# A change to a kernel

A Trainium2 kernel in Tile for eight cores. Each change is traced through the code before it is run; then its result is given, and at the end why.

## The inputs

From the reference program:

~~~python
kernel_name = 'mk_flamingo_gated_d1_seqx_r8_032073'
~~~

The reference program's inputs, by name, type and shape, before any split over the cores:

~~~text
x: bfloat16 [32, 64, 512]
ctx_4096: bfloat16 [32, 64, 512]
mask_BxSxS2_ff0: bfloat16 [32, 64, 64]
g_xattn: bfloat16 [1]
g_ffn: bfloat16 [1]
L0_xattn_wq: bfloat16 [512, 4096]
L0_xattn_wk: bfloat16 [512, 1024]
L0_xattn_wv: bfloat16 [512, 1024]
L0_xattn_wo: bfloat16 [4096, 512]
L0_ffn_route_w: bfloat16 [8, 512]
L0_ffn_A: bfloat16 [8, 16, 512]
L0_ffn_Bw: bfloat16 [8, 512, 16]
~~~

## The kernel

This version passes the check below.

~~~python
import math
import ml_dtypes
import numpy as np
import concourse.tile as tile
from concourse import mybir
from concourse.libnrt import (
    PhysicalAddress,
    get_dma_mask_from_physical,
    logical_to_physical_core_id,
)
BF = mybir.dt.bfloat16
F32 = mybir.dt.float32
ALU = mybir.AluOpType
ACTF = mybir.ActivationFunctionType
AX = mybir.AxisListType
SHARD = ("core_a", "core_b", "hbm")
EPS = 1e-5
NARM = 512
def input_shard_spec():
    return {
        "x": (SHARD, None, None),
        "ctx_4096": (SHARD, None, None),
        "mask_BxSxS2_ff0": (SHARD, None, None),
    }
def _tables():
    d, n = 128, 64
    inv = 1.0 / 10000.0 ** (np.arange(0, d, 2, dtype=np.float32) / d)
    ang = np.arange(n, dtype=np.float32)[None, :] * inv[:, None].astype(np.float32)
    cos = np.concatenate([np.cos(ang), np.cos(ang)], 0)
    sin = np.concatenate([np.sin(ang), np.sin(ang)], 0)
    sgn = np.concatenate([-np.ones((64, 1)), np.ones((64, 1))], 0)
    sc = 1.0 / math.sqrt(d)
    cols = [cos * sc, -sin * sgn * sc, cos, sin * sgn]
    return np.concatenate(cols, 1).astype(ml_dtypes.bfloat16)
def kernel(tc: tile.TileContext, ins: dict, outs: list) -> None:
    nc = tc.nc
    x, ctx, mask = ins["x"], ins["ctx_4096"], ins["mask_BxSxS2_ff0"]
    wq, wk, wv, wo = (ins["L0_xattn_" + n] for n in ("wq", "wk", "wv", "wo"))
    route, A, Bw = ins["L0_ffn_route_w"], ins["L0_ffn_A"], ins["L0_ffn_Bw"]
    out = outs[0]
    tab_d = nc.inline_tensor(_tables(), name="rope_tables")
    from contextlib import ExitStack
    with ExitStack() as es:
        const = es.enter_context(tc.tile_pool(name="const", bufs=1))
        wts = es.enter_context(tc.tile_pool(name="wts", bufs=1))
        work = es.enter_context(tc.tile_pool(name="work", bufs=3))
        es.enter_context(
            tc.manual_schedule(
                engines={
                    mybir.EngineType.PE,
                    mybir.EngineType.Activation,
                    mybir.EngineType.DVE,
                    mybir.EngineType.SP,
                }
            )
        )
        accp = es.enter_context(tc.psum_pool(name="accp", bufs=1))
        ps = es.enter_context(tc.psum_pool(name="ps", bufs=6))
        def bank(dt=F32):
            return ps.tile([128, 2048 // mybir.dt.size(dt)], dt, tag="w", name="w")
        zero = const.tile([128, 512], BF, name="zero")
        nc.vector.memset(zero[:], 0.0)
        ident_t = const.tile([128, 128], BF, name="ident")
        nc.gpsimd.memset(ident_t[:], 0.0)
        nc.gpsimd.affine_select(
            out=ident_t[:],
            in_=ident_t[:],
            compare_op=ALU.not_equal,
            fill=1.0,
            base=0,
            pattern=[[-1, 128]],
            channel_multiplier=1,
        )
        ident = ident_t[:]
        epst = const.tile([128, 1], F32, name="epst")
        nc.gpsimd.memset(epst[:], EPS)
        mhalf = const.tile([128, 1], F32, name="mhalf")
        nc.gpsimd.memset(mhalf[:], -0.5)
        ctx_t = [const.tile([128, 512], BF, name=f"ctx{t}") for t in range(2)]
        x_t = [const.tile([128, 512], BF, name=f"x{t}") for t in range(2)]
        cf = ctx[:, :, :].rearrange("b s d -> (b s) d")
        xf = x[:, :, :].rearrange("b s d -> (b s) d")
        wk_c = [wts.tile([128, 1024], BF, name=f"wk{c}") for c in range(4)]
        wv_c = [wts.tile([128, 1024], BF, name=f"wv{c}") for c in range(4)]
        wq_g = [wts.tile([128, 4, 512], BF, name=f"wq{g}") for g in range(8)]
        wo_g = [wts.tile([128, 4, 512], BF, name=f"wo{g}") for g in range(8)]
        tab = const.tile([128, 256], BF, name="tab")
        cq, sq, ck, sk = (tab[:, 64 * i : 64 + 64 * i] for i in range(4))
        gx = const.tile([128, 2], BF, name="gx")
        mk = const.tile([128, 4, 64], BF, name="mk")
        a_sb = const.tile([128, 512], BF, name="a_sb")
        r_sb = const.tile([8, 512], BF, name="r_sb")
        b_sb = const.tile([128, 4, 8, 16], BF, name="b_sb")
        for t in range(2):
            nc.sync.dma_start(out=ctx_t[t][:], in_=cf[t * 128 : (t + 1) * 128, :])
        for c in range(4):
            nc.sync.dma_start(out=wk_c[c][:], in_=wk[c * 128 : (c + 1) * 128, :])
        for t in range(2):
            nc.sync.dma_start(out=x_t[t][:], in_=xf[t * 128 : (t + 1) * 128, :])
        nc.scalar.dma_start(out=gx[:, 0:1], in_=ins["g_xattn"][None, :].to_broadcast([128, 1]))
        nc.scalar.dma_start(out=gx[:, 1:2], in_=ins["g_ffn"][None, :].to_broadcast([128, 1]))
        nc.scalar.dma_start(out=tab[:], in_=tab_d[:, :])
        for c in range(4):
            nc.sync.dma_start(out=wv_c[c][:], in_=wv[c * 128 : (c + 1) * 128, :])
        wqv = wq[:, :].rearrange("(c p) n -> p c n", p=128)
        for g in range(8):
            nc.sync.dma_start(out=wq_g[g][:], in_=wqv[:, :, g * 512 : (g + 1) * 512])
            if g == 0:
                mr = mask[:, :, :].rearrange("b q k -> q b k")
                nc.sync.dma_start(out=mk[0:64], in_=mr)
                nc.sync.dma_start(out=mk[64:128], in_=mr)
        for g in range(8):
            nc.sync.dma_start(
                out=wo_g[g][:],
                in_=wo[g * 512 : (g + 1) * 512, :].rearrange("(h p) n -> p h n", p=128),
            )
            if g == 3:
                nc.sync.dma_start(out=a_sb[:], in_=A[:, :, :].rearrange("e r d -> (e r) d"))
                nc.sync.dma_start(out=r_sb[:], in_=route[:, :])
                for c in range(4):
                    nc.sync.dma_start(
                        out=b_sb[:, c],
                        in_=Bw[:, c * 128 : (c + 1) * 128, :].rearrange("e o r -> o e r"),
                    )
        tg = const.tile([128, 2], F32, name="tg")
        nc.scalar.activation(tg[:], gx[:], ACTF.Tanh)
        def warm(n):
            wps = bank()
            for _ in range(n):
                nc.tensor.matmul(wps[:], zero[:, 0:128], zero[:], start=True, stop=True)
        def transpose_in(srcs, dst):
            for t in range(2):
                pt = bank(BF)
                for c in range(4):
                    nc.tensor.transpose(
                        pt[:, c * 128 : (c + 1) * 128], srcs[t][:, c * 128 : (c + 1) * 128], ident
                    )
                nc.vector.tensor_copy(
                    dst[:, :, t * 128 : (t + 1) * 128],
                    pt[:, 0:512].rearrange("p (c n) -> p c n", c=4),
                )
        warm(5)
        ctxT = const.tile([128, 4, 256], BF, name="ctxT")
        transpose_in(ctx_t, ctxT)
        warm(3)
        kps = [bank() for _ in range(4)]
        for c in range(4):
            for g in range(8):
                nc.tensor.matmul(
                    kps[g // 2][:, (g % 2) * 256 : (g % 2) * 256 + 256],
                    wk_c[c][:, g * 128 : (g + 1) * 128],
                    ctxT[:, c, :],
                    start=(c == 0 and g % 2 == 0),
                    stop=(c == 3 and g % 2 == 1),
                )
        def stats(src, mv):
            st = work.tile([128, 6], F32, name="st")
            nc.vector.bn_stats(st[:], src)
            nc.vector.bn_aggr(mv[:], st[:])
        xn = [work.tile([128, 512], BF, name=f"xn{t}") for t in range(2)]
        mvs = [work.tile([128, 2], F32, name=f"mv{t}") for t in range(2)]
        for t in range(2):
            stats(x_t[t][:], mvs[t])
        rs1 = [work.tile([128, 1], F32, name=f"rs{t}") for t in range(2)]
        for t in range(2):
            nc.gpsimd.tensor_scalar(rs1[t][:], mvs[t][:, 1:2], EPS, None, op0=ALU.add)
            nc.gpsimd.tensor_tensor(rs1[t][:], rs1[t][:], mhalf[:], op=ALU.pow)
        for t in range(2):
            nc.vector.tensor_scalar(
                xn[t][:], x_t[t][:], mvs[t][:, 0:1], rs1[t][:], op0=ALU.subtract, op1=ALU.mult
            )
        v_sb = const.tile([128, 2, 1024], BF, name="v_sb")
        vps = [
            [accp.tile([128, 512], F32, tag=f"acc{t}", name=f"acc{t}"), bank()] for t in range(2)
        ]
        for c in range(4):
            for t in range(2):
                for n in range(2):
                    nc.tensor.matmul(
                        vps[t][n][:],
                        ctxT[:, c, t * 128 : (t + 1) * 128],
                        wv_c[c][:, n * 512 : (n + 1) * 512],
                        start=(c == 0),
                        stop=(c == 3),
                    )
        kr = const.tile([128, 8, 256], BF, name="kr")
        kw = const.tile([128, 8, 256], BF, name="kw")
        for i in range(4):
            k0 = work.tile([128, 8, 64], BF, name="k0")
            k1 = work.tile([128, 8, 64], BF, name="k1")
            src = kps[i][:].rearrange("p (a s) -> p a s", s=64)
            nc.scalar.copy(k0[:], src)
            nc.scalar.copy(k1[0:64], src[64:128])
            nc.scalar.copy(k1[64:128], src[0:64])
            nc.vector.tensor_mul(k0[:], k0[:], ck.unsqueeze(1).to_broadcast([128, 8, 64]))
            nc.vector.tensor_mul(k1[:], k1[:], sk.unsqueeze(1).to_broadcast([128, 8, 64]))
            dst = kr[:, 2 * i : 2 * i + 2].rearrange("p g (b s) -> p (g b) s", s=64)
            nc.vector.tensor_add(dst, k0[:], k1[:])
            nc.gpsimd.tensor_copy(kw[0:64, 2 * i : 2 * i + 2], kr[64:128, 2 * i : 2 * i + 2])
            nc.gpsimd.tensor_copy(kw[64:128, 2 * i : 2 * i + 2], kr[0:64, 2 * i : 2 * i + 2])
            if i == 0:
                xnT = const.tile([128, 4, 256], BF, name="xnT")
                transpose_in(xn, xnT)
        attnT = [wts.tile([128, 4, 256], BF, name=f"at{g}") for g in range(8)]
        qa, qb, s_ps, pe_g, pn_g, pT_g, pt_g = {}, {}, {}, {}, {}, {}, {}
        sm_g = {}
        def q_proj(g, j):
            pq = bank()
            for hh in range(2):
                h = 2 * j + hh
                for c in range(4):
                    nc.tensor.matmul(
                        pq[:, hh * 256 : hh * 256 + 256],
                        wq_g[g][:, c, h * 128 : (h + 1) * 128],
                        xnT[:, c, :],
                        start=(c == 0),
                        stop=(c == 3),
                    )
            if j == 0:
                qa[g] = work.tile([128, 4, 4, 64], BF, name="qa")
                qb[g] = work.tile([128, 4, 4, 64], BF, name="qb")
            q0 = work.tile([128, 4, 2, 64], BF, name="q0")
            nc.scalar.copy(
                q0[:].rearrange("p b h s -> p h b s"),
                pq[:].rearrange("p (h b s) -> p h b s", h=2, s=64),
            )
            for tt, dst in ((cq, qa), (sq, qb)):
                nc.vector.tensor_mul(
                    dst[g][:, :, 2 * j : 2 * j + 2, :],
                    q0[:],
                    tt.unsqueeze(1).unsqueeze(1).to_broadcast([128, 4, 2, 64]),
                )
        def scores(g):
            s = bank()
            for p in range(2):
                for b in range(4):
                    o = s[:, (p * 4 + b) * 64 : (p * 4 + b) * 64 + 64]
                    for i, (qq, kk) in enumerate(((qa, kr), (qb, kw))):
                        nc.tensor.matmul(
                            o,
                            qq[g][:, b, 2 * p : 2 * p + 2, :].rearrange("p h s -> p (h s)"),
                            kk[:, g, b * 64 : (b + 1) * 64],
                            start=(i == 0),
                            stop=(i == 1),
                        )
            sm = sm_g[g] = work.tile([128, 8, 64], F32, name="sm")
            mx = work.tile([128, 8], F32, name="mx")
            nc.vector.tensor_add(
                sm[:].rearrange("p (a b) k -> p a (b k)", a=2),
                s[:].rearrange("p (a n) -> p a n", a=2),
                mk[:].rearrange("p b k -> p (b k)").unsqueeze(1).to_broadcast([128, 2, 256]),
            )
            nc.vector.tensor_reduce(mx[:], sm[:], axis=AX.X, op=ALU.max)
            nc.vector.tensor_tensor(
                sm[:], sm[:], mx[:].unsqueeze(2).to_broadcast([128, 8, 64]), op=ALU.subtract
            )
        def expo(g):
            pe = pe_g[g] = work.tile([128, 8, 64], BF, name="pe")
            nc.scalar.activation(pe[:], sm_g[g][:], ACTF.Exp)
        def norm_p(g):
            pe = pe_g[g]
            su = work.tile([128, 8], F32, name="su")
            nc.vector.tensor_reduce(su[:], pe[:], axis=AX.X, op=ALU.add)
            nc.vector.reciprocal(su[:], su[:])
            pn_g[g] = work.tile([128, 8, 64], BF, name="pn")
            nc.gpsimd.tensor_tensor(
                pn_g[g][:], pe[:], su[:].unsqueeze(2).to_broadcast([128, 8, 64]), op=ALU.mult
            )
        def p_trans(g):
            pt = bank(BF)
            pnf = pn_g[g][:].rearrange("p a k -> p (a k)")
            for p in range(2):
                for bp in range(2):
                    nc.tensor.transpose(
                        pt[:, (bp * 2 + p) * 128 : (bp * 2 + p) * 128 + 128],
                        pnf[:, (p * 2 + bp) * 128 : (p * 2 + bp) * 128 + 128],
                        ident,
                    )
            pT = pT_g[g] = work.tile([128, 2, 256], BF, name="pT")
            nc.scalar.copy(pT[:].rearrange("p a n -> p (a n)"), pt[:, 0:512])
        def attend(g):
            av = [bank() for _ in range(2)]
            for bp in range(2):
                for e in range(2):
                    r = slice(e * 64, e * 64 + 64)
                    nc.tensor.matmul(
                        av[e][:, bp * 256 : bp * 256 + 256],
                        v_sb[r, bp, g * 128 : (g + 1) * 128],
                        pT_g[g][r, bp, :],
                        start=True,
                        stop=True,
                    )
            dst = attnT[g][:].rearrange("p h (bp e s) -> p e bp h s", bp=2, e=2)
            for e in range(2):
                nc.scalar.copy(
                    dst[:, e], av[e][:].rearrange("p (bp h s) -> p bp h s", bp=2, h=4)
                )
        acc = [None, None]
        def o_proj(g, t):
            if g == 0:
                acc[t] = accp.tile([128, 512], F32, tag=f"acc{t}", name=f"acc{t}")
                nc.tensor.matmul(acc[t][:], ident, x_t[t][:], start=True, stop=False)
            for h in range(4):
                nc.tensor.matmul(
                    acc[t][:],
                    attnT[g][:, h, t * 128 : (t + 1) * 128],
                    wo_g[g][:, h, :],
                    start=False,
                    stop=(g == 7 and h == 3),
                )
        q_proj(0, 0)
        for t in range(2):
            for n in range(2):
                nc.scalar.activation(
                    v_sb[:, t, n * 512 : (n + 1) * 512], vps[t][n][:], ACTF.Copy, scale=tg[:, 0:1]
                )
        q_proj(0, 1)
        for i in range(1, 8):
            q_proj(i, 0)
            q_proj(i, 1)
            scores(i - 1)
            if i >= 5:
                o_proj(i - 5, 0)
            if i >= 2:
                p_trans(i - 2)
            expo(i - 1)
            if i >= 5:
                o_proj(i - 5, 1)
            if i >= 2:
                attend(i - 2)
            norm_p(i - 1)
        scores(7)
        o_proj(3, 0)
        p_trans(6)
        expo(7)
        o_proj(3, 1)
        attend(6)
        norm_p(7)
        arT = const.tile([128, 4, 136], BF, name="arT")
        pa = bank(BF)
        for c in range(4):
            nc.tensor.transpose(
                pa[:, c * 136 : c * 136 + 128], a_sb[:, c * 128 : (c + 1) * 128], ident
            )
            nc.tensor.transpose(
                pa[:, c * 136 + 128 : c * 136 + 136],
                r_sb[:, c * 128 : (c + 1) * 128],
                ident[0:8, 0:8],
            )
        nc.scalar.copy(arT[:].rearrange("p c n -> p (c n)"), pa[:, 0:544])
        bT = const.tile([128, 512], BF, name="bT")
        pb = bank(BF)
        for c in range(4):
            nc.tensor.transpose(
                pb[:, c * 128 : (c + 1) * 128],
                b_sb[:, c].rearrange("p e r -> p (e r)"),
                ident,
            )
        nc.vector.tensor_scalar(bT[:], pb[:, 0:512], tg[:, 1:2], None, op0=ALU.mult)
        o_proj(4, 0)
        o_proj(5, 0)
        o_proj(6, 0)
        p_trans(7)
        o_proj(4, 1)
        attend(7)
        o_proj(5, 1)
        o_proj(7, 0)
        o_sb = [const.tile([128, 512], BF, name=f"o{t}") for t in range(2)]
        warm_sq = const.tile([128, 1], F32, name="warm_sq")
        nc.scalar.activation(warm_sq[:], epst[:], ACTF.Sqrt)
        st_ = {}
        def ffn1(t):
            mv = work.tile([128, 2], F32, name="mvf")
            sd = work.tile([128, 1], F32, name="sd")
            x2 = st_[t] = work.tile([128, 512], F32, name="x2")
            xn2 = work.tile([128, 512], BF, name="xn2")
            stats(acc[t][:], mv)
            nc.scalar.activation(sd[:], mv[:, 1:2], ACTF.Sqrt, bias=epst[:])
            nc.vector.reciprocal(sd[:], sd[:])
            nc.vector.tensor_scalar(
                xn2[:], acc[t][:], mv[:, 0:1], sd[:], op0=ALU.subtract, op1=ALU.mult
            )
            nc.scalar.copy(x2[:], acc[t][:])
            return xn2
        def ffn2(t, xn2):
            pt = bank(BF)
            for c in range(4):
                nc.tensor.transpose(
                    pt[:, c * 128 : (c + 1) * 128], xn2[:, c * 128 : (c + 1) * 128], ident
                )
            x2T = work.tile([128, 512], BF, name="x2T")
            nc.vector.tensor_copy(x2T[:], pt[:, 0:512])
            return x2T
        def ffn3(t, x2T):
            ph = bank()
            for c in range(4):
                nc.tensor.matmul(
                    ph[:, 0:136],
                    x2T[:, c * 128 : (c + 1) * 128],
                    arT[:, c, :],
                    start=(c == 0),
                    stop=(c == 3),
                )
            m8 = work.tile([128, 1], F32, name="m8")
            rw = work.tile([128, 8], F32, name="rw")
            nc.vector.tensor_reduce(m8[:], ph[:, 128:136], axis=AX.X, op=ALU.max)
            nc.vector.tensor_scalar(
                rw[:], ph[:, 128:136], m8[:], m8[:], op0=ALU.is_equal, op1=ALU.mult
            )
            wh = work.tile([128, 8, 16], BF, name="wh")
            nc.vector.tensor_tensor(
                wh[:],
                ph[:, 0:128].rearrange("p (e r) -> p e r", e=8),
                rw[:].unsqueeze(2).to_broadcast([128, 8, 16]),
                op=ALU.mult,
            )
            return wh
        def ffn4(t, wh):
            pw = bank(BF)
            nc.tensor.transpose(pw[:, 0:128], wh[:].rearrange("p e r -> p (e r)"), ident)
            whT = work.tile([128, 128], BF, name="whT")
            nc.vector.tensor_copy(whT[:], pw[:, 0:128])
            return whT
        def ffn5(t, whT):
            pf = bank()
            nc.tensor.matmul(pf[:], whT[:], bT[:], start=True, stop=True)
            nc.vector.tensor_add(o_sb[t][:], pf[:], st_[t][:])
        xn2 = ffn1(0)
        o_proj(6, 1)
        x2T = ffn2(0, xn2)
        o_proj(7, 1)
        wh = ffn3(0, x2T)
        xn2b = ffn1(1)
        whT = ffn4(0, wh)
        ffn5(0, whT)
        x2Tb = ffn2(1, xn2b)
        wh = ffn3(1, x2Tb)
        whT = ffn4(1, wh)
        ffn5(1, whT)
        every = const.tile([128, 2, 7, 512], BF, name="every")
        of = out[:, :, :].rearrange("b s d -> (b s) d").rearrange("(r t p) f -> t p r f", t=2, p=128)
        with tc.collective(
            replica_groups=[list(range(8))], shared_outs=[every[:]], sems=2
        ) as cc:
            for arm in tc.SwitchCoreId([mybir.EngineType.Pool, mybir.EngineType.SP], n=NARM):
                chip = arm.logical - arm.logical % 8
                rank = arm.logical % 8
                phys = [logical_to_physical_core_id(chip + r, arm.node_id_4) for r in range(8)]
                masks = [get_dma_mask_from_physical(phys[r], phys[0]) for r in range(8)]
                if rank:
                    for t in range(2):
                        cc.remote_dma(
                            every[:, t, rank - 1, :],
                            o_sb[t][:],
                            remote_sem=cc.sems[t],
                            pid=PhysicalAddress.from_phys(phys[0], node_id=arm.node_id_4).pnc,
                            routing_id=arm.pa.rid,
                            dma_engine_mask=masks[rank],
                        )
                else:
                    inc = sum(bin(m).count("1") for m in masks[1:])
                    cc.wait_entry_barrier(synchronizes=[every[:]])
                    for t in range(2):
                        nc.sync.dma_start(out=of[t, :, 0], in_=o_sb[t][:])
                        cc.wait_inc(cc.sems[t], inc, acquire=[every[:, t]])
                        nc.sync.dma_start(out=of[t, :, 1:8], in_=every[:, t])
~~~

## The check

Each version is built for the chip and then run in the instruction-level simulator with its race detector on. The run must end, and the outputs must be finite and agree with the reference within bounds. A version can fail by a data race, a semaphore race, a deadlock, NaN or inf, wrong values, a read of memory that it has not written, or a refusal by the build. The simulator fills memory that was never written with NaN and refuses most reads of bytes that still belong to an earlier tile. Tile gives a tile its slot at its first write; tiles of one tag take their slots in the order in which the code first writes them, while other ready work may be reordered; a deadlock over slots is found when the kernel is built.

## Change 1, to the kernel above

~~~diff
--- before.py
+++ after.py
@@ -91,54 +91,73 @@
         a_sb = const.tile([128, 512], BF, name="a_sb")
         r_sb = const.tile([8, 512], BF, name="r_sb")
         b_sb = const.tile([128, 4, 8, 16], BF, name="b_sb")
-        for t in range(2):
-            nc.sync.dma_start(out=ctx_t[t][:], in_=cf[t * 128 : (t + 1) * 128, :])
+        nc.sync.dma_start(out=ctx_t[0][:], in_=cf[0:128, :])
+        nc.scalar.dma_start(out=ctx_t[1][:], in_=cf[128:256, :])
         for c in range(4):
             nc.sync.dma_start(out=wk_c[c][:], in_=wk[c * 128 : (c + 1) * 128, :])
+        nc.scalar.dma_start(out=tab[:], in_=tab_d[:, :])
+        nc.scalar.dma_start(out=gx[:, 0:1], in_=ins["g_xattn"][None, :].to_broadcast([128, 1]))
+        nc.scalar.dma_start(out=gx[:, 1:2], in_=ins["g_ffn"][None, :].to_broadcast([128, 1]))
         for t in range(2):
             nc.sync.dma_start(out=x_t[t][:], in_=xf[t * 128 : (t + 1) * 128, :])
-        nc.scalar.dma_start(out=gx[:, 0:1], in_=ins["g_xattn"][None, :].to_broadcast([128, 1]))
-        nc.scalar.dma_start(out=gx[:, 1:2], in_=ins["g_ffn"][None, :].to_broadcast([128, 1]))
-        nc.scalar.dma_start(out=tab[:], in_=tab_d[:, :])
         for c in range(4):
             nc.sync.dma_start(out=wv_c[c][:], in_=wv[c * 128 : (c + 1) * 128, :])
         wqv = wq[:, :].rearrange("(c p) n -> p c n", p=128)
-        for g in range(8):
-            nc.sync.dma_start(out=wq_g[g][:], in_=wqv[:, :, g * 512 : (g + 1) * 512])
-            if g == 0:
-                mr = mask[:, :, :].rearrange("b q k -> q b k")
-                nc.sync.dma_start(out=mk[0:64], in_=mr)
-                nc.sync.dma_start(out=mk[64:128], in_=mr)
-        for g in range(8):
+        def load_wq(g, lo=0, hi=512):
+            nc.sync.dma_start(
+                out=wq_g[g][:, :, lo:hi], in_=wqv[:, :, g * 512 + lo : g * 512 + hi]
+            )
+        def load_wo(g):
             nc.sync.dma_start(
                 out=wo_g[g][:],
                 in_=wo[g * 512 : (g + 1) * 512, :].rearrange("(h p) n -> p h n", p=128),
             )
-            if g == 3:
-                nc.sync.dma_start(out=a_sb[:], in_=A[:, :, :].rearrange("e r d -> (e r) d"))
-                nc.sync.dma_start(out=r_sb[:], in_=route[:, :])
-                for c in range(4):
-                    nc.sync.dma_start(
-                        out=b_sb[:, c],
-                        in_=Bw[:, c * 128 : (c + 1) * 128, :].rearrange("e o r -> o e r"),
-                    )
+        load_wq(0, 0, 256)
+        load_wq(0, 256, 512)
+        load_wq(1)
+        mr = mask[:, :, :].rearrange("b q k -> q b k")
+        nc.sync.dma_start(out=mk[0:64], in_=mr)
+        nc.sync.dma_start(out=mk[64:128], in_=mr)
+        load_wq(2)
+        load_wq(3)
+        load_wq(4)
+        load_wq(5)
+        load_wq(6)
+        load_wo(0)
+        load_wq(7)
+        for g in range(1, 6):
+            load_wo(g)
+        nc.sync.dma_start(out=a_sb[:], in_=A[:, :, :].rearrange("e r d -> (e r) d"))
+        nc.sync.dma_start(out=r_sb[:], in_=route[:, :])
+        for c in range(4):
+            nc.sync.dma_start(
+                out=b_sb[:, c],
+                in_=Bw[:, c * 128 : (c + 1) * 128, :].rearrange("e o r -> o e r"),
+            )
+        load_wo(6)
+        load_wo(7)
         tg = const.tile([128, 2], F32, name="tg")
         nc.scalar.activation(tg[:], gx[:], ACTF.Tanh)
         def warm(n):
             wps = bank()
             for _ in range(n):
                 nc.tensor.matmul(wps[:], zero[:, 0:128], zero[:], start=True, stop=True)
-        def transpose_in(srcs, dst):
+        xn_pt = []
+        def transpose_in(srcs, dst, copies=True):
             for t in range(2):
                 pt = bank(BF)
+                xn_pt.append(pt)
                 for c in range(4):
                     nc.tensor.transpose(
                         pt[:, c * 128 : (c + 1) * 128], srcs[t][:, c * 128 : (c + 1) * 128], ident
                     )
-                nc.vector.tensor_copy(
-                    dst[:, :, t * 128 : (t + 1) * 128],
-                    pt[:, 0:512].rearrange("p (c n) -> p c n", c=4),
-                )
+                if copies:
+                    copy_t(t, pt, dst)
+        def copy_t(t, pt, dst):
+            nc.vector.tensor_copy(
+                dst[:, :, t * 128 : (t + 1) * 128],
+                pt[:, 0:512].rearrange("p (c n) -> p c n", c=4),
+            )
         warm(5)
         ctxT = const.tile([128, 4, 256], BF, name="ctxT")
         transpose_in(ctx_t, ctxT)
@@ -165,27 +184,9 @@
         for t in range(2):
             nc.gpsimd.tensor_scalar(rs1[t][:], mvs[t][:, 1:2], EPS, None, op0=ALU.add)
             nc.gpsimd.tensor_tensor(rs1[t][:], rs1[t][:], mhalf[:], op=ALU.pow)
-        for t in range(2):
-            nc.vector.tensor_scalar(
-                xn[t][:], x_t[t][:], mvs[t][:, 0:1], rs1[t][:], op0=ALU.subtract, op1=ALU.mult
-            )
-        v_sb = const.tile([128, 2, 1024], BF, name="v_sb")
-        vps = [
-            [accp.tile([128, 512], F32, tag=f"acc{t}", name=f"acc{t}"), bank()] for t in range(2)
-        ]
-        for c in range(4):
-            for t in range(2):
-                for n in range(2):
-                    nc.tensor.matmul(
-                        vps[t][n][:],
-                        ctxT[:, c, t * 128 : (t + 1) * 128],
-                        wv_c[c][:, n * 512 : (n + 1) * 512],
-                        start=(c == 0),
-                        stop=(c == 3),
-                    )
         kr = const.tile([128, 8, 256], BF, name="kr")
         kw = const.tile([128, 8, 256], BF, name="kw")
-        for i in range(4):
+        def k_rope(i):
             k0 = work.tile([128, 8, 64], BF, name="k0")
             k1 = work.tile([128, 8, 64], BF, name="k1")
             src = kps[i][:].rearrange("p (a s) -> p a s", s=64)
@@ -198,9 +199,33 @@
             nc.vector.tensor_add(dst, k0[:], k1[:])
             nc.gpsimd.tensor_copy(kw[0:64, 2 * i : 2 * i + 2], kr[64:128, 2 * i : 2 * i + 2])
             nc.gpsimd.tensor_copy(kw[64:128, 2 * i : 2 * i + 2], kr[0:64, 2 * i : 2 * i + 2])
-            if i == 0:
+        k_rope(0)
+        for t in range(2):
+            nc.vector.tensor_scalar(
+                xn[t][:], x_t[t][:], mvs[t][:, 0:1], rs1[t][:], op0=ALU.subtract, op1=ALU.mult
+            )
+        k_rope(1)
+        v_sb = const.tile([128, 2, 1024], BF, name="v_sb")
+        vps = [
+            [accp.tile([128, 512], F32, tag=f"acc{t}", name=f"acc{t}"), bank()] for t in range(2)
+        ]
+        for c in range(4):
+            for t in range(2):
+                for n in range(2):
+                    nc.tensor.matmul(
+                        vps[t][n][:],
+                        ctxT[:, c, t * 128 : (t + 1) * 128],
+                        wv_c[c][:, n * 512 : (n + 1) * 512],
+                        start=(c == 0),
+                        stop=(c == 3),
+                    )
+            if c == 2:
                 xnT = const.tile([128, 4, 256], BF, name="xnT")
-                transpose_in(xn, xnT)
+                transpose_in(xn, xnT, copies=False)
+        for t in range(2):
+            copy_t(t, xn_pt[2 + t], xnT)
+        k_rope(2)
+        k_rope(3)
         attnT = [wts.tile([128, 4, 256], BF, name=f"at{g}") for g in range(8)]
         qa, qb, s_ps, pe_g, pn_g, pT_g, pt_g = {}, {}, {}, {}, {}, {}, {}
         sm_g = {}
@@ -308,35 +333,50 @@
                     start=False,
                     stop=(g == 7 and h == 3),
                 )
-        q_proj(0, 0)
-        for t in range(2):
-            for n in range(2):
-                nc.scalar.activation(
-                    v_sb[:, t, n * 512 : (n + 1) * 512], vps[t][n][:], ACTF.Copy, scale=tg[:, 0:1]
-                )
-        q_proj(0, 1)
-        for i in range(1, 8):
+        def v_copy(t, n):
+            nc.scalar.activation(
+                v_sb[:, t, n * 512 : (n + 1) * 512], vps[t][n][:], ACTF.Copy, scale=tg[:, 0:1]
+            )
+        for i in range(8):
             q_proj(i, 0)
+            if i == 0:
+                v_copy(0, 0)
+                v_copy(1, 0)
+            if i >= 2:
+                expo(i - 2)
+                norm_p(i - 2)
+            if i >= 3:
+                p_trans(i - 3)
             q_proj(i, 1)
-            scores(i - 1)
+            if i == 0:
+                v_copy(0, 1)
+                v_copy(1, 1)
+            if i >= 1:
+                scores(i - 1)
+            if i >= 3:
+                attend(i - 3)
             if i >= 5:
                 o_proj(i - 5, 0)
-            if i >= 2:
-                p_trans(i - 2)
-            expo(i - 1)
-            if i >= 5:
                 o_proj(i - 5, 1)
-            if i >= 2:
-                attend(i - 2)
-            norm_p(i - 1)
+        expo(6)
+        norm_p(6)
         scores(7)
+        p_trans(5)
         o_proj(3, 0)
+        attend(5)
+        expo(7)
+        norm_p(7)
         p_trans(6)
-        expo(7)
-        o_proj(3, 1)
+        o_proj(4, 0)
         attend(6)
-        norm_p(7)
         arT = const.tile([128, 4, 136], BF, name="arT")
+        for w_ in (a_sb, r_sb):
+            n_ = w_.shape[0]
+            ws = work.tile([128, 6], F32, name="st")
+            wm = work.tile([128, 2], F32, name="mvw")
+            nc.vector.bn_stats(ws[0:n_], w_[:])
+            nc.vector.bn_aggr(wm[0:n_], ws[0:n_])
+            nc.vector.tensor_scalar(w_[:], w_[:], wm[0:n_, 0:1], None, op0=ALU.subtract)
         pa = bank(BF)
         for c in range(4):
             nc.tensor.transpose(
@@ -347,7 +387,7 @@
                 r_sb[:, c * 128 : (c + 1) * 128],
                 ident[0:8, 0:8],
             )
-        nc.scalar.copy(arT[:].rearrange("p c n -> p (c n)"), pa[:, 0:544])
+        nc.vector.tensor_copy(arT[:].rearrange("p c n -> p (c n)"), pa[:, 0:544])
         bT = const.tile([128, 512], BF, name="bT")
         pb = bank(BF)
         for c in range(4):
@@ -357,86 +397,88 @@
                 ident,
             )
         nc.vector.tensor_scalar(bT[:], pb[:, 0:512], tg[:, 1:2], None, op0=ALU.mult)
-        o_proj(4, 0)
         o_proj(5, 0)
         o_proj(6, 0)
         p_trans(7)
+        o_proj(3, 1)
+        attend(7)
         o_proj(4, 1)
-        attend(7)
-        o_proj(5, 1)
         o_proj(7, 0)
         o_sb = [const.tile([128, 512], BF, name=f"o{t}") for t in range(2)]
-        warm_sq = const.tile([128, 1], F32, name="warm_sq")
-        nc.scalar.activation(warm_sq[:], epst[:], ACTF.Sqrt)
-        st_ = {}
-        def ffn1(t):
+        xb, x2, x2T, ph, mx, rv, wh, whT = ({} for _ in range(8))
+        def ffn_copy(t):
+            xb[t] = work.tile([128, 512], BF, name="xb")
+            x2[t] = work.tile([128, 512], F32, name="x2")
+            rv[t] = work.tile([128, 1], F32, name="rv")
+            nc.scalar.copy(xb[t][:, 0:256], acc[t][:, 0:256])
+            nc.vector.tensor_copy(xb[t][:, 256:512], acc[t][:, 256:512])
+        def ffn_stats(t):
             mv = work.tile([128, 2], F32, name="mvf")
-            sd = work.tile([128, 1], F32, name="sd")
-            x2 = st_[t] = work.tile([128, 512], F32, name="x2")
-            xn2 = work.tile([128, 512], BF, name="xn2")
             stats(acc[t][:], mv)
-            nc.scalar.activation(sd[:], mv[:, 1:2], ACTF.Sqrt, bias=epst[:])
-            nc.vector.reciprocal(sd[:], sd[:])
-            nc.vector.tensor_scalar(
-                xn2[:], acc[t][:], mv[:, 0:1], sd[:], op0=ALU.subtract, op1=ALU.mult
-            )
-            nc.scalar.copy(x2[:], acc[t][:])
-            return xn2
-        def ffn2(t, xn2):
+            nc.vector.tensor_scalar(rv[t][:], mv[:, 1:2], EPS, None, op0=ALU.add)
+            nc.vector.reciprocal(rv[t][:], rv[t][:])
+            nc.scalar.copy(x2[t][:], acc[t][:])
+        def ffn_trans(t):
             pt = bank(BF)
             for c in range(4):
                 nc.tensor.transpose(
-                    pt[:, c * 128 : (c + 1) * 128], xn2[:, c * 128 : (c + 1) * 128], ident
-                )
-            x2T = work.tile([128, 512], BF, name="x2T")
-            nc.vector.tensor_copy(x2T[:], pt[:, 0:512])
-            return x2T
-        def ffn3(t, x2T):
-            ph = bank()
+                    pt[:, c * 128 : (c + 1) * 128], xb[t][:, c * 128 : (c + 1) * 128], ident
+                )
+            x2T[t] = work.tile([128, 512], BF, name="x2T")
+            nc.scalar.copy(x2T[t][:], pt[:, 0:512])
+        def ffn_proj(t):
+            ph[t] = bank()
             for c in range(4):
                 nc.tensor.matmul(
-                    ph[:, 0:136],
-                    x2T[:, c * 128 : (c + 1) * 128],
+                    ph[t][:, 0:136],
+                    x2T[t][:, c * 128 : (c + 1) * 128],
                     arT[:, c, :],
                     start=(c == 0),
                     stop=(c == 3),
                 )
-            m8 = work.tile([128, 1], F32, name="m8")
-            rw = work.tile([128, 8], F32, name="rw")
-            nc.vector.tensor_reduce(m8[:], ph[:, 128:136], axis=AX.X, op=ALU.max)
-            nc.vector.tensor_scalar(
-                rw[:], ph[:, 128:136], m8[:], m8[:], op0=ALU.is_equal, op1=ALU.mult
-            )
-            wh = work.tile([128, 8, 16], BF, name="wh")
-            nc.vector.tensor_tensor(
-                wh[:],
-                ph[:, 0:128].rearrange("p (e r) -> p e r", e=8),
-                rw[:].unsqueeze(2).to_broadcast([128, 8, 16]),
-                op=ALU.mult,
-            )
-            return wh
-        def ffn4(t, wh):
+        def ffn_select(t):
+            mx[t] = work.tile([128, 1], F32, name="mxf")
+            nc.vector.tensor_reduce(mx[t][:], ph[t][:, 128:136], axis=AX.X, op=ALU.max)
+            wh[t] = work.tile([128, 8, 16], BF, name="wh")
+            nc.vector.scalar_tensor_tensor(
+                wh[t][:],
+                ph[t][:, 128:136].unsqueeze(2).to_broadcast([128, 8, 16]),
+                mx[t][:],
+                ph[t][:, 0:128].rearrange("p (e r) -> p e r", e=8),
+                op0=ALU.is_equal,
+                op1=ALU.mult,
+            )
+            nc.vector.tensor_mul(rv[t][:], rv[t][:], mx[t][:])
+        def ffn_whT(t):
             pw = bank(BF)
-            nc.tensor.transpose(pw[:, 0:128], wh[:].rearrange("p e r -> p (e r)"), ident)
-            whT = work.tile([128, 128], BF, name="whT")
-            nc.vector.tensor_copy(whT[:], pw[:, 0:128])
-            return whT
-        def ffn5(t, whT):
-            pf = bank()
-            nc.tensor.matmul(pf[:], whT[:], bT[:], start=True, stop=True)
-            nc.vector.tensor_add(o_sb[t][:], pf[:], st_[t][:])
-        xn2 = ffn1(0)
+            nc.tensor.transpose(pw[:, 0:128], wh[t][:].rearrange("p e r -> p (e r)"), ident)
+            whT[t] = work.tile([128, 128], BF, name="whT")
+            nc.vector.tensor_copy(whT[t][:], pw[:, 0:128])
+        def ffn_out(t):
+            for n in range(2):
+                pf = bank()
+                cs = slice(n * 256, n * 256 + 256)
+                nc.tensor.matmul(pf[:, 0:256], whT[t][:], bT[:, cs], start=True, stop=True)
+                nc.vector.scalar_tensor_tensor(
+                    o_sb[t][:, cs], pf[:, 0:256], rv[t][:], x2[t][:, cs], op0=ALU.mult, op1=ALU.add
+                )
+        ffn_copy(0)
+        ffn_stats(0)
+        o_proj(5, 1)
+        ffn_trans(0)
         o_proj(6, 1)
-        x2T = ffn2(0, xn2)
+        ffn_proj(0)
+        ffn_select(0)
         o_proj(7, 1)
-        wh = ffn3(0, x2T)
-        xn2b = ffn1(1)
-        whT = ffn4(0, wh)
-        ffn5(0, whT)
-        x2Tb = ffn2(1, xn2b)
-        wh = ffn3(1, x2Tb)
-        whT = ffn4(1, wh)
-        ffn5(1, whT)
+        ffn_copy(1)
+        ffn_whT(0)
+        ffn_stats(1)
+        ffn_trans(1)
+        ffn_out(0)
+        ffn_proj(1)
+        ffn_select(1)
+        ffn_whT(1)
+        ffn_out(1)
         every = const.tile([128, 2, 7, 512], BF, name="every")
         of = out[:, :, :].rearrange("b s d -> (b s) d").rearrange("(r t p) f -> t p r f", t=2, p=128)
         with tc.collective(
~~~

### Trace

1. Hunks in order.
   - Loads: `ctx_t[1]` moves to the scalar queue; `load_wq`/`load_wo` reorder weights, and `wq_g[0]` arrives in halves.
   - `transpose_in` gains `copies`, `xn_pt` and `copy_t`.
   - The K loop becomes `k_rope(i)`. V matmuls sit after `k_rope(1)`, with the xn transposes after c=2.
   - The main loop runs i=0..7 with softmax delayed one trip; `v_copy` is split; the tail is reordered.
   - `a_sb` and `r_sb` are mean-centred in place (tags `st`, `mvw`); the `arT` copy moves to VectorE.
   - The FFN becomes `ffn_copy` to `ffn_out`, with tiles `xb`, `x2`, `rv`, `mxf`, `wh`, `x2T`, `whT` and PSUM tag `w`. `warm_sq` goes.
   - The collective is unchanged.

2. Loads. Does every byte still arrive? `load_wq(0, 0, 256)` and `load_wq(0, 256, 512)` cover columns 0..511, followed by groups 1 to 7. `load_wo` runs 0, 1..5, 6, 7. `mk`, `a_sb`, `r_sb`, four `b_sb` slices, `tab` and both `gx` columns are all present. Tile orders each reader after its DMA. Nothing is missing.

3. PSUM slots at the front, tag `w`, six slots. Count the tiles: warm w0, ctx transposes w1 and w2, warm w3, `kps` w4..w7, V second halves w8 and w9, xn transposes w10 and w11. When w10 is first written, `kps` and V would hold 4+2=6. Can w10 get a slot? `k_rope(0)` and `k_rope(1)` precede it, and their `nc.scalar.copy(k0[:], src)` and k1 copies are the last readers of `kps[0]` and `kps[1]`. Those copies need only the K matmuls, which precede V on TensorE. Two slots free without waiting on w10, so no cycle.

4. The transposes stand between V matmuls c=2 and c=3. Could they clear the V groups' written-bits? The Trainium skill's PSUM page limits `first_mm` clearing to the output's bank; `pt` is its own bank. V accumulation is intact. `xn_pt` holds two ctx entries first, so `xn_pt[2 + t]` picks the xn tiles.

5. Main loop.
   - i=0: `q_proj(0,0)` takes w12, in a slot freed by `k_rope(2)` or by a `copy_t`. `v_copy(0,0)` and `v_copy(1,0)` read the `accp` tiles. `q_proj(0,1)` takes w13. `v_copy(0,1)` and `v_copy(1,1)` then free w8 and w9.
   - i=3: `q_proj(3,0)`, `expo(1)`, `norm_p(1)`, `p_trans(0)`, `q_proj(3,1)`, `scores(2)`, `attend(0)`. `pn_g[0]` was written at i=2 and `pT_g[0]` just before `attend(0)`.
   - i=7: `expo(5)`, `p_trans(4)`, `scores(6)`, `attend(4)`, `o_proj(2,·)`.

   Does any tag exceed three buffers? `sm` for group 3 is first written at i=4, after `expo(0)` at i=2. `pn` for group 5 reuses group 2's slot, read by `p_trans(2)` at i=5. `qa` for group i reuses group i-3, whose scores ran at trip i-2. All releases lie earlier in program order.

6. Tail. `expo(6)` follows `scores(6)`. `p_trans(5)` and `attend(5)` follow `norm_p(5)`; `p_trans(6)` follows `norm_p(6)`; `p_trans(7)` follows `norm_p(7)`. acc0 receives groups 0,1,2 in the loop, then 3,4,5,6,7. acc1 receives 0,1,2, then 3,4, then 5, 6 and 7 inside the FFN section. Each `attnT[g]` is written before use: `attend(7)` precedes `o_proj(7, 0)`. The first matmul starts at g=0 and the stop is at g=7. `acc[t]` reuses the `accp` slot only after `v_copy(t, 0)`. The accumulation is complete before `ffn_copy(t)`.

7. Weight centring. For `r_sb`, n_=8: `bn_stats` writes `ws[0:8]` and `bn_aggr` reads only those rows. The subtraction uses `wm[0:n_, 0:1]`, one scalar per partition, exactly in place. Both weights are transposed afterwards. No unwritten byte is read.

8. FFN algebra. Is it valid to skip normalising x? With centred rows, x·(A−mean A) equals (x−mean x)·A. So ph is the true projection divided by rstd, and argmax does not change. The gated product needs rstd², which is 1/(var+eps): `rv` is that reciprocal, and `ffn_select` multiplies it by `mx`. `ffn_out` forms pf·rv + x2. The algebra agrees. Rounding centred weights to bf16 adds a little noise; a near tie in routing could flip, but nothing printed shows that exceeds the bound.

9. Operands of `ffn_select`. The new instruction is `nc.vector.scalar_tensor_tensor(wh[t][:], ph[t][:, 128:136]...to_broadcast(...), mx[t][:], ph[t][:, 0:128]...)`. The scalar `mx[t]` is an SBUF pointer scalar. Where are the two tensor inputs? `ph[t] = bank()` comes from `ps`, a PSUM pool, so both in0 and in1 are in PSUM. The Trainium skill's PSUM page allows a VectorE instruction at most one tensor input from PSUM; a second is read as zeros by the chip with no error. Pointer scalars are exempt, but in1 is a tensor, and the `MATCH_VALUE_LOAD` exceptions do not apply. The removed code avoided this: `rw` was in SBUF and only `ph` was in PSUM. This operand pair is illegal.

10. How would that show? A build that checks operand rules refuses it. If nothing checks, a simulator following the chip gives in1=0, so `wh` is zero and the FFN term vanishes: finite wrong values. A simulator reading both operands would compute the intended result. The Trainium skill does not say which tool checks this.

11. Remaining instructions. `ffn_out` has one PSUM input, `pf`, with `x2` in SBUF and `rv` a pointer scalar: legal. `ffn_copy` has ScalarE and VectorE reading halves of one accumulator bank; Tile serialises same-bank accesses of two engines. `rv[t]` is first written in `ffn_stats(t)`, before `ffn_select(t)`. Tail PSUM tiles live together are few: `pw`, `pt`, two `pf`, `ph`, under six. The tag `xn2` gives way to `xb` of equal size, so space hardly moves. `epst` loses its reader, which harms nothing.

12. Ranking. Scheduling, slots and algebra close. The one fault is the `scalar_tensor_tensor` with two PSUM tensor inputs, present on every schedule. Since it breaks an operand rule visible at construction, a refusal by the build is the likeliest first failure; wrong values follow if it is let through, and a pass remains possible if neither tool models the rule.

Verdict before the run: the build refuses it (chance of passing: 24 in 100).

### Result

The version was refused by the build.

~~~text
AssertionError: scalar_tensor_tensor: in0 and in1 cannot both be in PSUM; an instruction reads at most one non-scalar input from PSUM (copy one to SBUF first)
~~~

## Trying a fix

Step 9 found it: the message's in0 is `ph[t][:, 128:136]`, its in1 `ph[t][:, 0:128]`, both from one `bank()`. One must come from SBUF; copying the eight fp32 logits costs least and keeps the fused select. `ffn_out` already mixes `pf` with SBUF `x2`.

~~~diff
--- before.py
+++ after.py
@@ -440,8 +440,10 @@
             mx[t] = work.tile([128, 1], F32, name="mxf")
             nc.vector.tensor_reduce(mx[t][:], ph[t][:, 128:136], axis=AX.X, op=ALU.max)
+            lg = work.tile([128, 8], F32, name="lg")
+            nc.vector.tensor_copy(lg[:], ph[t][:, 128:136])
             wh[t] = work.tile([128, 8, 16], BF, name="wh")
             nc.vector.scalar_tensor_tensor(
                 wh[t][:],
-                ph[t][:, 128:136].unsqueeze(2).to_broadcast([128, 8, 16]),
+                lg[:].unsqueeze(2).to_broadcast([128, 8, 16]),
                 mx[t][:],
                 ph[t][:, 0:128].rearrange("p (e r) -> p e r", e=8),
~~~

In0 now lies in SBUF and only in1 in PSUM. The fp32 copy keeps the bits, so `is_equal` still matches the maximum reduced from `ph`. The new tag `lg` takes three small slots, written once per t. What remains is what the refusal hid: slot order in the new schedule, and bf16 rounding of centred weights, which could flip a near tie in routing. Slots appear to close, so a pass is likely. Chance of passing: 82 in 100.

The patched version passed the check.

The run confirms that moving the logits to SBUF cures the refusal, and that the rest of the change passes the check in the simulator; the patched version was not run on a chip. The patch keeps the `scalar_tensor_tensor` and adds one VectorE copy and the small tile `lg` to each call of `ffn_select`; up to `wh` that makes three VectorE instructions, as many as in the earlier kernel. Copying `ph[t][:, 0:128]` to SBUF instead would also satisfy the rule, with a larger tile.

## Why change 1 failed

The builder's assertion decides the case: one VectorE instruction reads at most one non-scalar input from PSUM. The Trainium skill's page on PSUM sets the same limit. The assertion fires while `ffn_select` is being built, before any schedule matters. The earlier kernel kept within the limit because its `tensor_scalar` put the winner's weight into `rw`, an SBUF tile, and the multiply took only `ph` from PSUM.

On a chip. The build refuses this version, so no program exists and nothing reaches a chip.

The trace in hindsight. The forecast was right, and step 9 decided it. Step 10 left open which tool checks the operands; the refusal settles that the builder does, so the alternatives in steps 10 and 12, wrong values or a pass if unchecked, fall away. The patched version keeps the rest of the change, so its pass shows that the bf16 rounding and routing ties that step 8 doubted stay within the check's bounds.

To carry over. When a change gives a VectorE instruction two tensor inputs, trace each to its pool; at most one may lie in PSUM: two slices of one PSUM tile count as two inputs, while a per-partition pointer scalar does not count.
